# A change to a kernel

A Trainium2 kernel in raw Bass. Each change is traced through the code before it is run; then its result is given, and at the end why.

## The inputs

The reference program's inputs, by name, type and shape:

~~~text
x: float32 [32, 112, 512]
ctx_2048: float32 [32, 375, 512]
mask_Bx1xSxS2_ff0: float32 [32, 1, 112, 375]
L0_xattn_Wq: float32 [512, 512]
L0_xattn_bq: float32 [512]
L0_xattn_Wk: float32 [512, 128]
L0_xattn_bk: float32 [128]
L0_xattn_Wv: float32 [512, 128]
L0_xattn_bv: float32 [128]
L0_xattn_Wo: float32 [512, 512]
L0_xattn_bo: float32 [512]
L0_xattn_gamma: float32 [512]
L0_xattn_beta: float32 [512]
L1_xattn_Wq: float32 [512, 512]
L1_xattn_bq: float32 [512]
L1_xattn_Wk: float32 [512, 128]
L1_xattn_bk: float32 [128]
L1_xattn_Wv: float32 [512, 128]
L1_xattn_bv: float32 [128]
L1_xattn_Wo: float32 [512, 512]
L1_xattn_bo: float32 [512]
L1_xattn_gamma: float32 [512]
L1_xattn_beta: float32 [512]
~~~

## The kernel

This version passes the check below.

~~~python
import concourse.bass as bass
from concourse import mybir
from contextlib import ExitStack
F32 = mybir.dt.float32
BF16 = mybir.dt.bfloat16
U32 = mybir.dt.uint32
I32 = mybir.dt.int32
ALU = mybir.AluOpType
ACT = mybir.ActivationFunctionType
AX_X = mybir.AxisListType.X
B, S, S2, D = 32, 112, 375, 512
NH, NKV, HD = 32, 8, 16
NG = NH // NKV
LAYERS = 2
P = 128
DC = D // P
KC = 3
KCS = S2 // KC
GL = NG * S
SCALE = float(HD) ** -0.5
EPS = 1e-6
LOWEST = -3.0e38
TERMS = [(0, 0), (0, 1), (1, 0), (1, 1), (0, 2), (2, 0)]
NT = len(TERMS)
KT = NT * HD
PARTS = 3
KM = KT + PARTS
MLOADS = 4
MROW = B * S * S2 // (MLOADS * KCS)
assert MROW * MLOADS * KCS == B * S * S2
PIECES = 12
HALF = PIECES // 2
NPV = PIECES // 2
RING = 6
HEADS_AT = [0, 0, 0, 2, 3, 4, 4, 3, 3, 5, 5, 3]
VALUES_AT = [2, 4, 7, 8, 10]
HEAD0 = [sum(HEADS_AT[:k]) for k in range(PIECES + 1)]
HH = NH // 2
NSTACK = 2 * NT
assert KCS * KC == S2 and HEAD0[-1] == NH and KM <= P and HEAD0[8] == HH
def units(L, i):
    main = i if L == 0 else i - 1
    ahead = i - 1 if L == 0 else i + 1
    post = ahead - 1
    proj = main + 1
    return main, ahead, post, proj
def exists(L, i):
    if i is None:
        return True, True, True, True
    return tuple(0 <= b < B for b in units(L, i))
def need(eng, sem, value):
    if isinstance(value, int) and value <= 0:
        return
    eng.wait_ge(sem, value)
def piece(k):
    half, chunk, pair = k // HALF, (k % HALF) // 2, k % 2
    return chunk, [4 * half + 2 * pair + j for j in range(2)]
def cross_attention_two_layers(nc, xT_d, x_d, ctxT_d, mask_d, mflat_d, W, out):
    with ExitStack() as ctx:
        def sb(name, shape, dt=F32):
            return ctx.enter_context(nc.sbuf_tensor(name, shape, dt))
        def ps(name, shape, dt=F32):
            return ctx.enter_context(nc.psum_tensor(name, shape, dt))
        def sem(name):
            return ctx.enter_context(nc.semaphore(name))
        def per_layer(make, name, *a):
            return [make(f"{name}{L}", *a) for L in range(LAYERS)]
        wq = per_layer(sb, "wq", [P, DC, NG, P])
        wk = per_layer(sb, "wk", [P, DC, P])
        wv = per_layer(sb, "wv", [P, DC, P])
        wo = per_layer(sb, "wo", [P, NG, D])
        bq = per_layer(sb, "bq", [P, NG])
        bqs = per_layer(sb, "bqs", [P, NG])
        bk = per_layer(sb, "bk", [P, 1])
        bv = per_layer(sb, "bv", [KCS, P])
        bo = per_layer(sb, "bo", [S, D])
        gamma = per_layer(sb, "gamma", [S, D])
        beta = per_layer(sb, "beta", [S, D])
        ident = sb("ident", [P, P])
        ident4 = sb("ident4", [S, NG, S])
        negident = sb("negident", [S, S], BF16)
        neghalf = sb("neghalf", [S, 1])
        zero = sb("zero", [S, 1])
        pause = sb("pause", [S, 1])
        mcols = sb("mcols", [KCS, MLOADS])
        mcol = sb("mcol", [KCS, 1])
        mrow = sb("mrow", [1, 2])
        mflag = sb("mflag", [1, 1], I32)
        ctxT = per_layer(sb, "ctxT", [P, DC, S2])
        xT = per_layer(sb, "xT", [P, DC, S])
        xin = sb("xin", [S, D])
        mask = per_layer(sb, "mask", [S, S2])
        qf = sb("qf", [P, GL])
        qr = sb("qr", [P, GL])
        qp = sb("qp", [P, PARTS, GL], BF16)
        kf = sb("kf", [P, S2])
        kr = sb("kr", [P, S2])
        kp = per_layer(sb, "kp", [P, PARTS, S2], BF16)
        qs = per_layer(sb, "qs", [P, NKV, GL], BF16)
        ks = per_layer(sb, "ks", [P, NKV, S2], BF16)
        vs = per_layer(sb, "vs", [KCS, KC, NKV, HD, 2])
        scratch = sb("scratch", [S, S2])
        mx = per_layer(sb, "mx", [S, NH])
        mr = sb("mr", [S, HH])
        mp = sb("mp", [S, PARTS, HH], BF16)
        mT = sb("mT", [PARTS * HH, S], BF16)
        probs = sb("probs", [KCS, RING, 2, GL])
        mbits = probs[:, :, :, :].rearrange("p a b c -> p (a b c)").bitcast(U32)
        oraw = [sb(f"oraw{h}", [P, GL]) for h in range(2)]
        oc = sb("oc", [P, GL])
        osum = sb("osum", [P, GL])
        orec = sb("orec", [P, GL])
        on = sb("on", [P, GL])
        res = per_layer(sb, "res", [S, D])
        tsum = sb("tsum", [S, D])
        stats = sb("stats", [S, 6])
        mv = sb("mv", [S, 2])
        veps = sb("veps", [S, 1])
        rstd = sb("rstd", [S, 1])
        zg = sb("zg", [S, D])
        y = per_layer(sb, "y", [S, D])
        sc = [ps(f"sc{h}", [P, 2, 512]) for h in range(2)]
        ms = [ps(f"ms{h}", [P, 512]) for h in range(2)]
        pv = ps("pv", [P, 512])
        job = ps("job", [P, 512])
        w_in = sem("w_in")
        mf_in = [sem(f"mf_in{n}") for n in range(2)]
        consts = sem("consts")
        ids = sem("ids")
        idd = sem("idd")
        flag_col = sem("flag_col")
        flag_row = sem("flag_row")
        flag_ok = sem("flag_ok")
        ctx_in = per_layer(sem, "ctx_in")
        mask_in = per_layer(sem, "mask_in")
        xT_in = sem("xT_in")
        x_in = sem("x_in")
        k_ps = per_layer(sem, "k_ps")
        v_ps = per_layer(sem, "v_ps")
        q_ps = per_layer(sem, "q_ps")
        o_ps = per_layer(sem, "o_ps")
        t_ps = sem("t_ps")
        mt_ps = per_layer(sem, "mt_ps")
        k_evac = per_layer(sem, "k_evac")
        q_evac = per_layer(sem, "q_evac")
        k_p1 = per_layer(sem, "k_p1")
        k_r = per_layer(sem, "k_r")
        k_p2 = per_layer(sem, "k_p2")
        k_p3 = per_layer(sem, "k_p3")
        q_p1 = per_layer(sem, "q_p1")
        q_r = per_layer(sem, "q_r")
        q_p2 = per_layer(sem, "q_p2")
        q_p3 = per_layer(sem, "q_p3")
        v_ready = per_layer(sem, "v_ready")
        xT_ready = sem("xT_ready")
        stack = [[sem(f"stack{L}{h}") for h in range(2)] for L in range(LAYERS)]
        m_rows = [[sem(f"m_rows{L}{h}") for h in range(2)] for L in range(LAYERS)]
        ms_ps = per_layer(sem, "ms_ps")
        m_masked = per_layer(sem, "m_masked")
        max_done = per_layer(sem, "max_done")
        m_part = per_layer(sem, "m_part")
        mt_evac = per_layer(sem, "mt_evac")
        sc_ps = per_layer(sem, "sc_ps")
        exp_done = per_layer(sem, "exp_done")
        pv_ps = per_layer(sem, "pv_ps")
        pv_evac = [[sem(f"pv_evac{L}{h}") for h in range(2)] for L in range(LAYERS)]
        o_in = per_layer(sem, "o_in")
        sum_in = per_layer(sem, "sum_in")
        o_rec = per_layer(sem, "o_rec")
        on_ready = per_layer(sem, "on_ready")
        res_ready = per_layer(sem, "res_ready")
        o_evac = per_layer(sem, "o_evac")
        ln = per_layer(sem, "ln")
        rs_ready = per_layer(sem, "rs_ready")
        zg_ready = per_layer(sem, "zg_ready")
        y_ready = per_layer(sem, "y_ready")
        out_done = sem("out_done")
        NW = 10 * LAYERS
        block = ctx.enter_context(nc.Block())
        @block.sync
        def _(sp):
            def load_ctx(L, b):
                sp.dma_start(ctxT[L][:, :, :].rearrange("p a b -> p (a b)"), ctxT_d[b]).then_inc(ctx_in[L], 16)
            def load_mask(L, b):
                sp.dma_start(mask[L][:, :], mask_d[b]).then_inc(mask_in[L], 16)
            def load_xT(b):
                sp.dma_start(xT[0][:, :, :].rearrange("p a b -> p (a b)"), xT_d[b]).then_inc(xT_in, 16)
            def load_x(b):
                sp.dma_start(xin[:, :], x_d[b]).then_inc(x_in, 16)
            def stack_terms(L, h, dst, src, which, of=range(PARTS)):
                for t, parts in enumerate(TERMS):
                    if parts[which] not in of:
                        continue
                    sp.dma_start(dst[HD * t:HD * t + HD, 4 * h:4 * h + 4, :].rearrange("d g n -> d (g n)"),
                                 src[64 * h:64 * h + 64, parts[which], :]).then_inc(stack[L][h], 16)
            def max_rows(L, h, count):
                sp.wait_ge(mt_evac[L], count)
                sp.dma_start(qs[L][KT:KM, 4 * h:4 * h + 4, :].rearrange("p g n -> p (g n)"), mT[:, :])\
                  .then_inc(m_rows[L][h], 16)
            def outputs(L, h, count):
                sp.wait_ge(pv_evac[L][h], count)
                sp.dma_start(osum[64 * h:64 * h + 64, :], oraw[h][1::2, :]).then_inc(sum_in[L], 16)
                sp.dma_start(oc[64 * h:64 * h + 64, :], oraw[h][0::2, :]).then_inc(o_in[L], 16)
            def slot(L, i, has):
                main, ahead, post, proj = units(L, i)
                m_ok, a_ok, p_ok, j_ok = has
                O = 1 - L
                def count(value):
                    return value if isinstance(value, int) else sp.snap(value)
                mains, projs, aheads = count(main), count(proj), count(ahead)
                projs1, aheads1 = count(proj + 1), count(ahead + 1)
                main_half2 = count(2 * main + 2)
                ahead_half1 = count(2 * ahead + 1)
                post_scores = count(PIECES * ahead)
                normalized = count(2 * ahead)
                queries_proj, queries_ahead = count(2 * proj + 2), count(2 * ahead + 2)
                if a_ok:
                    sp.wait_ge(q_p3[O], queries_ahead)
                    stack_terms(O, 0, qs[O], qp, 0, of=(2,))
                if p_ok:
                    outputs(O, 1, aheads)
                if a_ok:
                    need(sp, sc_ps[O], post_scores)
                    load_mask(O, aheads)
                    stack_terms(O, 1, ks[O], kp[O], 1)
                if m_ok:
                    max_rows(L, 1, main_half2)
                if a_ok:
                    stack_terms(O, 1, qs[O], qp, 0)
                if L == 0 and j_ok:
                    need(sp, q_ps[0], projs)
                    load_xT(projs)
                if L == 0 and m_ok:
                    need(sp, res_ready[0], mains)
                    load_x(mains)
                if a_ok and not (isinstance(ahead, int) and ahead + 1 >= B):
                    sp.wait_ge(v_ps[O], aheads1)
                    load_ctx(O, aheads1)
                if m_ok:
                    if p_ok:
                        sp.wait_ge(on_ready[O], normalized)
                    outputs(L, 0, projs)
                if a_ok:
                    max_rows(O, 0, ahead_half1)
                if p_ok and O == 1:
                    sp.wait_ge(y_ready[1], aheads)
                    sp.dma_start(out[post], y[1][:, :]).then_inc(out_done, 16)
                if j_ok:
                    sp.wait_ge(k_p3[L], projs1)
                    stack_terms(L, 0, ks[L], kp[L], 1)
                    sp.wait_ge(q_p1[L], queries_proj)
                    stack_terms(L, 0, qs[L], qp, 0, of=(0,))
                    sp.wait_ge(q_p2[L], queries_proj)
                    stack_terms(L, 0, qs[L], qp, 0, of=(1,))
            def load_rows(L):
                for dst, key in ((bv, "bv"), (bo, "bo"), (gamma, "gamma"), (beta, "beta")):
                    n = dst[L].shape[0]
                    sp.dma_start(dst[L][:, :], W[L][key].to_broadcast([n, dst[L].shape[1]])).then_inc(w_in, 16)
            for L in range(LAYERS):
                sp.dma_start(wk[L][:, :, :].rearrange("p a b -> p (a b)"), W[L]["Wk"]).then_inc(w_in, 16)
                load_ctx(L, 0)
                sp.dma_start(wq[L][:, :, :, :].rearrange("p a b c -> p (a b c)"), W[L]["Wq"]).then_inc(w_in, 16)
                sp.dma_start(wv[L][:, :, :].rearrange("p a b -> p (a b)"), W[L]["Wv"]).then_inc(w_in, 16)
                sp.dma_start(wo[L][:, :, :].rearrange("p a b -> p (a b)"), W[L]["Wo"]).then_inc(w_in, 16)
                sp.dma_start(bq[L][:, :], W[L]["bq"]).then_inc(w_in, 16)
                sp.dma_start(bk[L][:, :], W[L]["bk"]).then_inc(w_in, 16)
                load_rows(L)
            for n in range(MLOADS):
                need(sp, flag_col, n - 1)
                sp.dma_start(mbits[:, MROW * (n % 2):MROW * (n % 2 + 1)], mflat_d[n]).then_inc(mf_in[n % 2], 16)
            sp.wait_ge(consts, 1)
            run(sp, slot)
            sp.wait_ge(out_done, 16 * B)
        @block.gpsimd
        def _(pool):
            nc.gpsimd.memset(ident[:, :], 0.0).then_inc(ids, 1)
            nc.gpsimd.memset(ident4[:, :, :], 0.0).then_inc(ids, 1)
            nc.gpsimd.memset(negident[:, :], 0.0).then_inc(ids, 1)
            nc.gpsimd.memset(zero[:, :], 0.0).then_inc(ids, 1)
            nc.gpsimd.memset(neghalf[:, :], -0.5).then_inc(ids, 1)
            pool.wait_ge(ids, 5)
            nc.gpsimd.affine_select(out=ident[:, :], in_=ident[:, :], compare_op=ALU.not_equal, fill=1.0,
                                    base=0, pattern=[[-1, P]], channel_multiplier=1).then_inc(idd, 1)
            nc.gpsimd.affine_select(out=ident4[:, :, :], in_=ident4[:, :, :], compare_op=ALU.not_equal, fill=1.0,
                                    base=0, pattern=[[0, NG], [-1, S]], channel_multiplier=1).then_inc(idd, 1)
            nc.gpsimd.affine_select(out=negident[:, :], in_=negident[:, :], compare_op=ALU.not_equal, fill=-1.0,
                                    base=0, pattern=[[-1, S]], channel_multiplier=1).then_inc(idd, 1)
            def slot(L, i, has):
                main, ahead, post, proj = units(L, i)
                m_ok, a_ok, p_ok, j_ok = has
                O = 1 - L
                def max_parts(U, h, b):
                    cols = mx[U][:, HH * h:HH * h + HH]
                    done = 4 * (2 * b + h)
                    pool.wait_ge(max_done[U], NH * b + HH * (h + 1))
                    if h == 1:
                        pool.wait_ge(mt_ps[U], 2 * b + 1)
                    elif m_ok:
                        pool.wait_ge(mt_ps[L], 2 * main + 2)
                    nc.gpsimd.tensor_tensor(mp[:, 0, :], cols, zero[:, :].to_broadcast([S, HH]), ALU.add).then_inc(m_part[U], 1)
                    pool.wait_ge(m_part[U], done + 1)
                    nc.gpsimd.tensor_tensor(mr[:, :], cols, mp[:, 0, :], ALU.subtract).then_inc(m_part[U], 1)
                    pool.wait_ge(m_part[U], done + 2)
                    nc.gpsimd.tensor_tensor(mp[:, 1, :], mr[:, :], zero[:, :].to_broadcast([S, HH]), ALU.add).then_inc(m_part[U], 1)
                    pool.wait_ge(m_part[U], done + 3)
                    nc.gpsimd.tensor_tensor(mp[:, 2, :], mr[:, :], mp[:, 1, :], ALU.subtract)\
                      .then_inc(m_part[U], 1)
                if m_ok:
                    max_parts(L, 1, main)
                if p_ok and O == 0:
                    pool.wait_ge(x_in, 16 * (post + 1))
                    need(pool, o_evac[0], post)
                    nc.gpsimd.tensor_tensor(res[0][:, :], xin[:, :], bo[0][:, :], ALU.add).then_inc(res_ready[0], 1)
                if p_ok:
                    for h in range(2):
                        cols = slice(GL // 2 * h, GL // 2 * (h + 1))
                        if h == 0:
                            pool.wait_ge(o_in[O], 32 * (post + 1))
                        pool.wait_ge(o_rec[O], 4 * post + 2 * h + 2)
                        nc.gpsimd.tensor_tensor(on[:, cols], oc[:, cols], orec[:, cols], ALU.mult)\
                          .then_inc(on_ready[O], 1)
                if j_ok:
                    pool.wait_ge(k_p1[L], proj + 1)
                    nc.gpsimd.tensor_tensor(kr[:, :], kf[:, :], kp[L][:, 0, :], ALU.subtract).then_inc(k_r[L], 1)
                    pool.wait_ge(k_p2[L], proj + 1)
                    nc.gpsimd.tensor_tensor(kp[L][:, 2, :], kr[:, :], kp[L][:, 1, :], ALU.subtract).then_inc(k_p3[L], 1)
                if p_ok:
                    pool.wait_ge(ln[O], 3 * (post + 1))
                    nc.gpsimd.tensor_tensor(rstd[:, :], veps[:, :], neghalf[:, :], ALU.pow).then_inc(rs_ready[O], 1)
                if a_ok:
                    max_parts(O, 0, ahead)
                if a_ok and O == 1:
                    pool.wait_ge(y_ready[0], ahead + 1)
                    need(pool, o_evac[1], ahead)
                    nc.gpsimd.tensor_tensor(res[1][:, :], y[0][:, :], bo[1][:, :], ALU.add).then_inc(res_ready[1], 1)
                if j_ok:
                    for h in range(2):
                        cols = slice(GL // 2 * h, GL // 2 * (h + 1))
                        pool.wait_ge(q_p1[L], 2 * proj + h + 1)
                        nc.gpsimd.tensor_tensor(qr[:, cols], qf[:, cols], qp[:, 0, cols], ALU.subtract)\
                          .then_inc(q_r[L], 1)
                    for h in range(2):
                        cols = slice(GL // 2 * h, GL // 2 * (h + 1))
                        pool.wait_ge(q_p2[L], 2 * proj + h + 1)
                        nc.gpsimd.tensor_tensor(qp[:, 2, cols], qr[:, cols], qp[:, 1, cols], ALU.subtract)\
                          .then_inc(q_p3[L], 1)
            pool.wait_ge(w_in, 16 * NW)
            run(pool, slot)
        @block.scalar
        def _(act):
            def slot(L, i, has):
                main, ahead, post, proj = units(L, i)
                m_ok, a_ok, p_ok, j_ok = has
                O = 1 - L
                def exp(k):
                    if not m_ok:
                        return
                    act.wait_ge(sc_ps[L], PIECES * main + k + 1)
                    if k >= RING:
                        act.wait_ge(pv_ps[L], NPV * main + (k - RING) // 2 + 1)
                    elif p_ok:
                        act.wait_ge(pv_ps[O], NPV * post + (PIECES - RING + k) // 2 + 1)
                    nc.scalar.activation(probs[:, k % RING, :, :], sc[k % 2][0:KCS, :, 0:GL], ACT.Exp)\
                      .then_inc(exp_done[L], 1)
                def pv_out(U, h, b, before):
                    act.wait_ge(pv_ps[U], NPV * b + 3 * (h + 1))
                    if before is not None:
                        act.wait_ge(sum_in[before[0]], 32 * (before[1] + 1))
                        act.wait_ge(o_in[before[0]], 32 * (before[1] + 1))
                    nc.scalar.copy(oraw[h][:, :], pv[:, 0:GL]).then_inc(pv_evac[U][h], 1)
                def m_out(U, h, b, rows):
                    act.wait_ge(mt_ps[U], 2 * b + h + 1)
                    if rows is not None:
                        need(act, m_rows[rows[0]][1 - h], 16 * rows[1])
                    nc.scalar.copy(mT[:, :], job[0:PARTS * HH, 0:S]).then_inc(mt_evac[U], 1)
                for k in range(PIECES):
                    if k == 9 and p_ok and O == 0:
                        act.wait_ge(t_ps, post + 1)
                        need(act, q_ps[1], post)
                        nc.scalar.copy(xT[1][:, :, :].rearrange("p a b -> p (a b)"), job[:, 0:GL])\
                          .then_inc(xT_ready, 1)
                    if k == 0 and p_ok:
                        first, last = isinstance(main, int) and main < 1, isinstance(main, int) and main > B
                        pv_out(O, 1, post, (O, post - 1) if last else None if first else (L, main - 1))
                    if k == 4 and j_ok:
                        act.wait_ge(k_ps[L], proj + 1)
                        if a_ok:
                            act.wait_ge(k_r[O], ahead + 1)
                        if m_ok:
                            act.wait_ge(stack[L][0], 16 * NSTACK * (main + 1))
                            act.wait_ge(stack[L][1], 16 * NSTACK * (main + 1))
                        nc.scalar.activation(kf[:, :], job[:, 0:S2], ACT.Identity, bias=bk[L][:, 0:1])\
                          .then_inc(k_evac[L], 1)
                        act.wait_ge(k_evac[L], proj + 1)
                        nc.scalar.copy(kp[L][:, 0, :], kf[:, :]).then_inc(k_p1[L], 1)
                    exp(k)
                    if k == 2 and m_ok:
                        m_out(L, 1, main, (L, main + 1))
                    if k == 5 and j_ok:
                        act.wait_ge(k_r[L], proj + 1)
                        nc.scalar.copy(kp[L][:, 1, :], kr[:, :]).then_inc(k_p2[L], 1)
                    if k == 7 and m_ok:
                        pv_out(L, 0, main, (O, post) if p_ok else None)
                    if k == 8 and a_ok:
                        m_out(O, 0, ahead, (L, main + 1) if m_ok else None)
                    if k == 10 and j_ok:
                        act.wait_ge(q_ps[L], proj + 1)
                        if a_ok:
                            act.wait_ge(q_r[O], 2 * (ahead + 1))
                            act.wait_ge(stack[O][0], 16 * NSTACK * (ahead + 1))
                            act.wait_ge(stack[O][1], 16 * NSTACK * (ahead + 1))
                        for c in range(NG):
                            nc.scalar.activation(qf[:, S * c:S * c + S], job[:, S * c:S * c + S], ACT.Identity,
                                                 bias=bqs[L][:, c:c + 1], scale=SCALE).then_inc(q_evac[L], 1)
                        for h in range(2):
                            cols = slice(GL // 2 * h, GL // 2 * (h + 1))
                            act.wait_ge(q_evac[L], NG * proj + 2 * h + 2)
                            nc.scalar.copy(qp[:, 0, cols], qf[:, cols]).then_inc(q_p1[L], 1)
                if j_ok:
                    for h in range(2):
                        cols = slice(GL // 2 * h, GL // 2 * (h + 1))
                        act.wait_ge(q_r[L], 2 * proj + h + 1)
                        nc.scalar.copy(qp[:, 1, cols], qr[:, cols]).then_inc(q_p2[L], 1)
            act.wait_ge(w_in, 16 * NW)
            act.wait_ge(consts, 1 + LAYERS)
            run(act, slot)
        @block.vector
        def _(dve):
            for L in range(LAYERS):
                nc.vector.memset(qs[L][:, :, :].bitcast(U32), 0)
                nc.vector.memset(ks[L][:, :, :], 1.0)
                last = nc.vector.memset(vs[L][:, :, :, :, 1], 1.0)
            last.then_inc(consts, 1)
            dve.wait_ge(w_in, 16 * NW)
            for L in range(LAYERS):
                nc.vector.tensor_scalar(bqs[L][:, :], bq[L][:, :], SCALE, None, ALU.mult).then_inc(consts, 1)
            for n in range(MLOADS):
                dve.wait_ge(mf_in[n % 2], 16 * (n // 2 + 1))
                nc.vector.tensor_reduce(mcols[:, n:n + 1], mbits[:, MROW * (n % 2):MROW * (n % 2 + 1)], AX_X, ALU.max).then_inc(flag_col, 1)
            dve.wait_ge(flag_col, MLOADS)
            nc.vector.tensor_reduce(mcol[:, :], mcols[:, :], AX_X, ALU.max).then_inc(flag_col, 1)
            dve.wait_ge(flag_row, 1)
            nc.vector.tensor_reduce(mrow[:, 0:1], job[0:1, 0:KCS], AX_X, ALU.max).then_inc(flag_ok, 1)
            dve.wait_ge(flag_ok, 1)
            nc.vector.tensor_scalar(mflag[:, :], mrow[:, 0:1], 0.0, None, ALU.is_gt).then_inc(flag_ok, 1)
            def slots(masked):
                def slot(L, i, has):
                    main, ahead, post, proj = units(L, i)
                    m_ok, a_ok, p_ok, j_ok = has
                    O = 1 - L
                    def maximum(hh):
                        dve.wait_ge(ms_ps[O], NH * ahead + hh + 1)
                        if masked:
                            nc.vector.tensor_tensor(scratch[:, :], ms[hh % 2][0:S, 0:S2], mask[O][:, :], ALU.add)\
                              .then_inc(m_masked[O], 1)
                            dve.wait_ge(m_masked[O], NH * ahead + hh + 1)
                            nc.vector.tensor_reduce(mx[O][:, hh:hh + 1], scratch[:, :], AX_X, ALU.max)\
                              .then_inc(max_done[O], 1)
                            dve.wait_ge(max_done[O], NH * ahead + hh + 1)
                        else:
                            nc.vector.tensor_reduce(mx[O][:, hh:hh + 1], ms[hh % 2][0:S, 0:S2], AX_X, ALU.max)\
                              .then_inc(max_done[O], 1)
                    def reciprocal(n):
                        if n == 0:
                            dve.wait_ge(sum_in[O], 32 * (post + 1))
                        nc.vector.reciprocal(orec[:, S * n:S * n + S], osum[:, S * n:S * n + S])\
                          .then_inc(o_rec[O], 1)
                    def statistics():
                        dve.wait_ge(o_evac[O], post + 1)
                        nc.vector.bn_stats(stats[:, :], tsum[:, :]).then_inc(ln[O], 1)
                    def deviation():
                        dve.wait_ge(ln[O], 3 * post + 1)
                        nc.vector.memset(pause[:, :], 0.0)
                        nc.vector.bn_aggr(mv[:, :], stats[:, :]).then_inc(ln[O], 1)
                        dve.wait_ge(ln[O], 3 * post + 2)
                        nc.vector.tensor_scalar(veps[:, :], mv[:, 1:2], EPS, None, ALU.add).then_inc(ln[O], 1)
                    def result_rows():
                        dve.wait_ge(rs_ready[O], post + 1)
                        dve.wait_ge(zg_ready[O], post + 1)
                        if O == 1:
                            need(dve, out_done, 16 * post)
                        else:
                            need(dve, t_ps, post)
                            need(dve, res_ready[1], post)
                        nc.vector.scalar_tensor_tensor(out=y[O][:, :], in0=zg[:, :], scalar=rstd[:, 0:1], in1=beta[O][:, :],
                                                       op0=ALU.mult, op1=ALU.add).then_inc(y_ready[O], 1)
                    for k in range(PIECES):
                        if k == 2 and a_ok:
                            dve.wait_ge(v_ps[O], ahead + 1)
                            if p_ok:
                                dve.wait_ge(pv_ps[O], NPV * (post + 1))
                            nc.vector.tensor_tensor(
                                vs[O][:, :, :, :, 0], job[0:KCS, 0:KC * P].rearrange("p (c g d) -> p c g d", c=KC, d=HD),
                                bv[O][:, :].rearrange("p (g d) -> p g d", d=HD).unsqueeze(1)
                                .to_broadcast([KCS, KC, NKV, HD]), ALU.add).then_inc(v_ready[O], 1)
                        if k == 7 and p_ok:
                            dve.wait_ge(o_ps[O], post + 1)
                            dve.wait_ge(res_ready[O], post + 1)
                            nc.vector.tensor_tensor(tsum[:, :], job[0:S, 0:D], res[O][:, :], ALU.add)\
                              .then_inc(o_evac[O], 1)
                        if a_ok:
                            if k == (3 if masked else 7):
                                dve.wait_ge(mask_in[O], 16 * (ahead + 1))
                        for hh in range(HEAD0[k], HEAD0[k + 1]):
                            if a_ok:
                                maximum(hh)
                            step = hh - HEAD0[k]
                            if k in (3, 4) and p_ok and step < 2:
                                reciprocal(2 * (k - 3) + step)
                            if k == 7 and p_ok and step == 0:
                                statistics()
                            if k == 7 and p_ok and step == 1:
                                deviation()
                            if k == 8 and p_ok and step == 0:
                                result_rows()
                        if k == 7 and p_ok:
                            nc.vector.scalar_tensor_tensor(out=zg[:, :], in0=tsum[:, :], scalar=mv[:, 0:1], in1=gamma[O][:, :],
                                                           op0=ALU.subtract, op1=ALU.mult).then_inc(zg_ready[O], 1)
                return slot
            dve.wait_ge(flag_ok, 2)
            any_mask = dve.value_load(mflag[0:1, 0:1], min_val=0, max_val=1)
            with dve.If(any_mask == 0):
                run(dve, slots(False))
            with dve.Else():
                run(dve, slots(True))
        @block.tensor
        def _(pe):
            def slots(masked):
                def slot(L, i, has):
                    main, ahead, post, proj = units(L, i)
                    m_ok, a_ok, p_ok, j_ok = has
                    O = 1 - L
                    job_free = [(q_evac[O], NG * (ahead + 1)) if a_ok else (mt_evac[L], 2 * main + 1) if m_ok else None]
                    def take_job_bank():
                        if job_free[0] is not None:
                            pe.wait_ge(*job_free[0])
                    def scores(k):
                        chunk, groups = piece(k)
                        if k == 0 or k == HALF:
                            pe.wait_ge(m_rows[L][k // HALF], 16 * (main + 1))
                        if k >= 2:
                            pe.wait_ge(exp_done[L], PIECES * main + k - 1)
                        elif p_ok:
                            pe.wait_ge(exp_done[O], PIECES * post + PIECES - 1 + k)
                        rows = slice(KCS * chunk, KCS * chunk + KCS)
                        for j, g in enumerate(groups):
                            last = nc.tensor.matmul(sc[k % 2][0:KCS, j, 0:GL], ks[L][0:KM, g, rows], qs[L][0:KM, g, :],
                                                    start=True, stop=not masked)
                            if masked:
                                last = nc.tensor.matmul(sc[k % 2][0:KCS, j, 0:GL], mask[L][:, rows],
                                                        ident4[:, :, :].rearrange("p c l -> p (c l)"),
                                                        start=False, stop=True)
                        last.then_inc(sc_ps[L], 1)
                    def maximum(hh):
                        if hh % HH == 0:
                            pe.wait_ge(stack[O][hh // HH], 16 * NSTACK * (ahead + 1))
                        if hh >= 2:
                            pe.wait_ge(max_done[O], NH * ahead + hh - 1)
                        elif m_ok:
                            pe.wait_ge(max_done[L], NH * main + NH - 1 + hh)
                        g, c = hh // NG, hh % NG
                        nc.tensor.matmul(ms[hh % 2][0:S, 0:S2], qs[O][0:KT, g, S * c:S * c + S], ks[O][0:KT, g, :],
                                         start=True, stop=True).then_inc(ms_ps[O], 1)
                    def values(U, q, b, before):
                        half, chunk = q // KC, q % KC
                        pe.wait_ge(exp_done[U], PIECES * b + 2 * q + 2)
                        if q == 0:
                            pe.wait_ge(v_ready[U], b + 1)
                            if before is not None:
                                pe.wait_ge(pv_evac[before[0]][1], before[1] + 1)
                        if q == KC:
                            pe.wait_ge(pv_evac[U][0], b + 1)
                        for j in range(4):
                            last = nc.tensor.matmul(pv[32 * j:32 * j + 32, 0:GL], vs[U][:, chunk, 4 * half + j, :, :].rearrange("s d two -> s (d two)"),
                                                    probs[:, (2 * q + j // 2) % RING, j % 2, :],
                                                    start=(chunk == 0), stop=(chunk == KC - 1))
                        last.then_inc(pv_ps[U], 1)
                    def max_columns(U, h, b):
                        take_job_bank()
                        pe.wait_ge(m_part[U], 4 * (2 * b + h + 1))
                        nc.tensor.matmul(job[0:PARTS * HH, 0:S], mp[:, :, :].rearrange("p a b -> p (a b)"), negident[:, :],
                                         start=True, stop=True).then_inc(mt_ps[U], 1)
                        job_free[0] = (mt_evac[U], 2 * b + h + 1)
                    def project_values(chunks):
                        if 0 in chunks:
                            take_job_bank()
                            pe.wait_ge(ctx_in[O], 16 * (ahead + 1))
                        for c in chunks:
                            for t in range(DC):
                                last = nc.tensor.matmul(job[0:KCS, P * c:P * c + P], ctxT[O][:, t, KCS * c:KCS * c + KCS],
                                                        wv[O][:, t, :], start=(t == 0), stop=(t == DC - 1))
                        if KC - 1 in chunks:
                            last.then_inc(v_ps[O], 1)
                            job_free[0] = (v_ready[O], ahead + 1)
                    def project_keys(chunks):
                        if 0 in chunks:
                            take_job_bank()
                            pe.wait_ge(ctx_in[L], 16 * (proj + 1))
                        for t in chunks:
                            last = nc.tensor.matmul(job[:, 0:S2], wk[L][:, t, :], ctxT[L][:, t, :],
                                                    start=(t == 0), stop=(t == DC - 1))
                        if DC - 1 in chunks:
                            last.then_inc(k_ps[L], 1)
                            job_free[0] = (k_evac[L], proj + 1)
                    def project_outputs(heads):
                        if 0 in heads:
                            take_job_bank()
                            pe.wait_ge(on_ready[O], 2 * post + 1)
                        if 2 in heads:
                            pe.wait_ge(on_ready[O], 2 * post + 2)
                        for c in heads:
                            last = nc.tensor.matmul(job[0:S, 0:D], on[:, S * c:S * c + S], wo[O][:, c, :],
                                                    start=(c == 0), stop=(c == NG - 1))
                        if NG - 1 in heads:
                            last.then_inc(o_ps[O], 1)
                            job_free[0] = (o_evac[O], post + 1)
                    def transpose_rows():
                        take_job_bank()
                        pe.wait_ge(y_ready[0], post + 1)
                        for t in range(DC):
                            last = nc.tensor.transpose(job[:, S * t:S * t + S], y[0][:, P * t:P * t + P], ident[0:S, 0:S])
                        last.then_inc(t_ps, 1)
                        job_free[0] = (xT_ready, post + 1)
                    def project_queries(heads):
                        if 0 in heads:
                            take_job_bank()
                            if L == 0:
                                pe.wait_ge(xT_in, 16 * (proj + 1))
                            else:
                                pe.wait_ge(xT_ready, proj + 1)
                        for c in heads:
                            for t in range(DC):
                                last = nc.tensor.matmul(job[:, S * c:S * c + S], wq[L][:, t, c, :], xT[L][:, t, :],
                                                        start=(t == 0), stop=(t == DC - 1))
                        if NG - 1 in heads:
                            last.then_inc(q_ps[L], 1)
                    for k in range(PIECES):
                        head = iter(range(HEAD0[k], HEAD0[k + 1]) if a_ok else ())
                        def next_maximum(n=1):
                            for hh in [h for _, h in zip(range(n), head)]:
                                maximum(hh)
                        if m_ok:
                            scores(k)
                        next_maximum()
                        if k == 1 and a_ok:
                            project_values((1, 2))
                        if k == 3 and j_ok:
                            project_keys((0, 1))
                        if k == 5 and p_ok:
                            project_outputs((0,))
                        if k == 6 and p_ok:
                            project_outputs((2,))
                        if k == 9 and j_ok:
                            project_queries((0,))
                        if k == 10 and j_ok:
                            project_queries((2,))
                        next_maximum()
                        if k == 0 and p_ok:
                            values(O, NPV - 1, post, None)
                        if k in VALUES_AT and m_ok:
                            values(L, VALUES_AT.index(k), main, (O, post) if p_ok else None)
                        next_maximum()
                        if k == 0 and a_ok:
                            project_values((0,))
                        if k == 2 and m_ok:
                            max_columns(L, 1, main)
                        if k == 3 and j_ok:
                            project_keys((2, 3))
                        if k == 5 and p_ok:
                            project_outputs((1,))
                        if k == 6 and p_ok:
                            project_outputs((3,))
                        if k == 8 and a_ok:
                            max_columns(O, 0, ahead)
                        if k == 9 and j_ok:
                            project_queries((1,))
                        if k == 10 and j_ok:
                            project_queries((3,))
                        next_maximum(NH)
                        if k == 8 and p_ok and O == 0:
                            transpose_rows()
                return slot
            pe.wait_ge(idd, 3)
            pe.wait_ge(w_in, 16 * NW)
            pe.wait_ge(flag_col, MLOADS + 1)
            nc.tensor.transpose(job[0:1, 0:KCS], mcol[:, :], ident[0:KCS, 0:KCS]).then_inc(flag_row, 1)
            pe.wait_ge(flag_ok, 2)
            any_mask = pe.value_load(mflag[0:1, 0:1], min_val=0, max_val=1)
            with pe.If(any_mask == 0):
                run(pe, slots(False))
            with pe.Else():
                run(pe, slots(True))
def run(eng, slot):
    FIRST, STEADY, LAST = -1, 3, B - 2
    for i in range(FIRST, STEADY):
        for L in range(LAYERS):
            slot(L, i, exists(L, i))
    with eng.Fori(STEADY, LAST) as i:
        for L in range(LAYERS):
            slot(L, i, exists(L, None))
    for i in range(LAST, B + 2):
        for L in range(LAYERS):
            slot(L, i, exists(L, i))
def kernel(**inputs):
    import numpy as np
    import concourse.bacc as bacc
    from concourse.bass_utils import run_bass_kernel_spmd
    nc = bacc.Bacc("TRN2", target_bir_lowering=False, num_devices=1)
    arrays = {}
    def put(name, a):
        a = np.ascontiguousarray(a)
        arrays["in_" + name] = a
        return nc.dram_tensor("in_" + name, a.shape, mybir.dt.from_np(a.dtype), kind="ExternalInput").ap()
    x = np.asarray(inputs["x"])
    c = np.asarray(inputs["ctx_2048"])
    m = np.asarray(inputs["mask_Bx1xSxS2_ff0"])
    xT_d = put("xT", x.reshape(B, S, DC, P).transpose(0, 3, 2, 1).reshape(B, P, DC * S))
    x_d = put("x", x)
    ctxT_d = put("ctxT", c.reshape(B, S2, DC, P).transpose(0, 3, 2, 1).reshape(B, P, DC * S2))
    mask_d = put("mask", m.reshape(B, S, S2))
    mflat_d = put("mask_bits", m.reshape(MLOADS, KCS, MROW).view(np.uint32))
    W = []
    for L in range(LAYERS):
        w = {k: np.asarray(inputs[f"L{L}_xattn_{k}"])
             for k in ("Wq", "bq", "Wk", "bk", "Wv", "bv", "Wo", "bo", "gamma", "beta")}
        W.append({
            "Wq": put(f"Wq{L}", w["Wq"].reshape(DC, P, 2, 4, NG, HD).transpose(1, 0, 4, 2, 5, 3).reshape(P, DC * D)),
            "Wk": put(f"Wk{L}", w["Wk"].reshape(DC, P, 2, 4, HD).transpose(1, 0, 2, 4, 3).reshape(P, DC * P)),
            "Wv": put(f"Wv{L}", w["Wv"].reshape(DC, P, P).transpose(1, 0, 2).reshape(P, DC * P)),
            "Wo": put(f"Wo{L}", w["Wo"].reshape(NKV, NG, HD, D).transpose(0, 2, 1, 3).reshape(P, NG * D)),
            "bq": put(f"bq{L}", w["bq"].reshape(2, 4, NG, HD).transpose(0, 3, 1, 2).reshape(P, NG)),
            "bk": put(f"bk{L}", w["bk"].reshape(2, 4, HD).transpose(0, 2, 1).reshape(P, 1)),
            "bv": put(f"bv{L}", w["bv"].reshape(1, P)),
            "bo": put(f"bo{L}", w["bo"].reshape(1, D)),
            "gamma": put(f"gamma{L}", w["gamma"].reshape(1, D)),
            "beta": put(f"beta{L}", w["beta"].reshape(1, D)),
        })
    out = nc.dram_tensor("out", (B, S, D), F32, kind="ExternalOutput").ap()
    cross_attention_two_layers(nc, xT_d, x_d, ctxT_d, mask_d, mflat_d, W, out)
    r = run_bass_kernel_spmd(nc, [arrays], core_ids=[0])
    return r.results[0]["out"]
~~~

## The check

Each version is built for the chip and then run in the instruction-level simulator with its race detector on. The run must end, and the outputs must be finite and agree with the reference within bounds. A version can fail by a data race, a semaphore race, a deadlock, NaN or inf, wrong values, a read of memory that it has not written, or a refusal by the build. The simulator fills memory that was never written with NaN and refuses most reads of bytes that still belong to an earlier tile.

## Change 1, to the kernel above

~~~diff
--- before.py
+++ after.py
@@ -32,6 +32,7 @@
 HALF = PIECES // 2
 NPV = PIECES // 2
 RING = 6
+MSB = 4
 HEADS_AT = [0, 0, 0, 2, 3, 4, 4, 3, 3, 5, 5, 3]
 VALUES_AT = [2, 4, 7, 8, 10]
 HEAD0 = [sum(HEADS_AT[:k]) for k in range(PIECES + 1)]
@@ -119,8 +120,8 @@
         rstd = sb("rstd", [S, 1])
         zg = sb("zg", [S, D])
         y = per_layer(sb, "y", [S, D])
-        sc = [ps(f"sc{h}", [P, 2, 512]) for h in range(2)]
-        ms = [ps(f"ms{h}", [P, 512]) for h in range(2)]
+        sc = ps("sc", [P, 2, 512])
+        ms = [ps(f"ms{h}", [P, 512]) for h in range(MSB)]
         pv = ps("pv", [P, 512])
         job = ps("job", [P, 512])
         w_in = sem("w_in")
@@ -360,7 +361,7 @@
                         act.wait_ge(pv_ps[L], NPV * main + (k - RING) // 2 + 1)
                     elif p_ok:
                         act.wait_ge(pv_ps[O], NPV * post + (PIECES - RING + k) // 2 + 1)
-                    nc.scalar.activation(probs[:, k % RING, :, :], sc[k % 2][0:KCS, :, 0:GL], ACT.Exp)\
+                    nc.scalar.activation(probs[:, k % RING, :, :], sc[0:KCS, :, 0:GL], ACT.Exp)\
                       .then_inc(exp_done[L], 1)
                 def pv_out(U, h, b, before):
                     act.wait_ge(pv_ps[U], NPV * b + 3 * (h + 1))
@@ -451,14 +452,14 @@
                     def maximum(hh):
                         dve.wait_ge(ms_ps[O], NH * ahead + hh + 1)
                         if masked:
-                            nc.vector.tensor_tensor(scratch[:, :], ms[hh % 2][0:S, 0:S2], mask[O][:, :], ALU.add)\
+                            nc.vector.tensor_tensor(scratch[:, :], ms[hh % MSB][0:S, 0:S2], mask[O][:, :], ALU.add)\
                               .then_inc(m_masked[O], 1)
                             dve.wait_ge(m_masked[O], NH * ahead + hh + 1)
                             nc.vector.tensor_reduce(mx[O][:, hh:hh + 1], scratch[:, :], AX_X, ALU.max)\
                               .then_inc(max_done[O], 1)
                             dve.wait_ge(max_done[O], NH * ahead + hh + 1)
                         else:
-                            nc.vector.tensor_reduce(mx[O][:, hh:hh + 1], ms[hh % 2][0:S, 0:S2], AX_X, ALU.max)\
+                            nc.vector.tensor_reduce(mx[O][:, hh:hh + 1], ms[hh % MSB][0:S, 0:S2], AX_X, ALU.max)\
                               .then_inc(max_done[O], 1)
                     def reciprocal(n):
                         if n == 0:
@@ -538,28 +539,28 @@
                         chunk, groups = piece(k)
                         if k == 0 or k == HALF:
                             pe.wait_ge(m_rows[L][k // HALF], 16 * (main + 1))
-                        if k >= 2:
-                            pe.wait_ge(exp_done[L], PIECES * main + k - 1)
+                        if k >= 1:
+                            pe.wait_ge(exp_done[L], PIECES * main + k)
                         elif p_ok:
-                            pe.wait_ge(exp_done[O], PIECES * post + PIECES - 1 + k)
+                            pe.wait_ge(exp_done[O], PIECES * post + PIECES)
                         rows = slice(KCS * chunk, KCS * chunk + KCS)
                         for j, g in enumerate(groups):
-                            last = nc.tensor.matmul(sc[k % 2][0:KCS, j, 0:GL], ks[L][0:KM, g, rows], qs[L][0:KM, g, :],
+                            last = nc.tensor.matmul(sc[0:KCS, j, 0:GL], ks[L][0:KM, g, rows], qs[L][0:KM, g, :],
                                                     start=True, stop=not masked)
                             if masked:
-                                last = nc.tensor.matmul(sc[k % 2][0:KCS, j, 0:GL], mask[L][:, rows],
+                                last = nc.tensor.matmul(sc[0:KCS, j, 0:GL], mask[L][:, rows],
                                                         ident4[:, :, :].rearrange("p c l -> p (c l)"),
                                                         start=False, stop=True)
                         last.then_inc(sc_ps[L], 1)
                     def maximum(hh):
                         if hh % HH == 0:
                             pe.wait_ge(stack[O][hh // HH], 16 * NSTACK * (ahead + 1))
-                        if hh >= 2:
-                            pe.wait_ge(max_done[O], NH * ahead + hh - 1)
+                        if hh >= MSB:
+                            pe.wait_ge(max_done[O], NH * ahead + hh + 1 - MSB)
                         elif m_ok:
-                            pe.wait_ge(max_done[L], NH * main + NH - 1 + hh)
+                            pe.wait_ge(max_done[L], NH * main + NH + 1 - MSB + hh)
                         g, c = hh // NG, hh % NG
-                        nc.tensor.matmul(ms[hh % 2][0:S, 0:S2], qs[O][0:KT, g, S * c:S * c + S], ks[O][0:KT, g, :],
+                        nc.tensor.matmul(ms[hh % MSB][0:S, 0:S2], qs[O][0:KT, g, S * c:S * c + S], ks[O][0:KT, g, :],
                                          start=True, stop=True).then_inc(ms_ps[O], 1)
                     def values(U, q, b, before):
                         half, chunk = q // KC, q % KC
~~~

### Trace

1. The diff, in order.
 - `MSB = 4` is a new constant.
 - `sc` goes from two `[P, 2, 512]` PSUM tensors to one; `ms` goes from two one-bank tensors to four.
 - The Exp in `exp(k)` reads `sc` without an index.
 - DVE `maximum` indexes `ms[hh % MSB]` in both the masked and unmasked branch.
 - PE `scores`: the `exp_done` waits are tightened; both matmul outputs go to `sc`.
 - PE `maximum`: the `max_done` waits are loosened to a distance of four; the output is `ms[hh % MSB]`.

2. Space and operands. `sc` takes 2 x 2 KiB, which is two banks. `ms` takes four, `pv` one, `job` one: eight banks of eight, as 4 + 2 + 1 + 1 was. Each score matmul writes 448 fp32 in one bank (`sc[0:KCS, j, 0:GL]`), each maximum 375 in one bank, inside the one-bank limit the Trainium skill states in its PSUM page. The Exp source keeps the shape [125, 2, 448]. No `sc[k % 2]` or `ms[hh % 2]` is left over.

3. Is `sc` ever overwritten before its Exp has read it? For k >= 1 the wait is `PIECES * main + k`. Exp of pieces 0..k-1 of this batch gives exactly that count: k=1 asks for 12·main+1 (exp(0) done), k=6 for 12·main+6 (exp(5)), k=11 for 12·main+11 (exp(10)). For k=0 the wait is `exp_done[O]` at 12·post+12, the twelfth Exp of the previous slot's main: slot (0, i) has post = i-2, and slot (1, i-1) has main = i-2; slot (1, i) has post = i, and slot (0, i) has main = i. The counts fit.

4. What of k=0 with `p_ok` false? Slot (0,0) is the first use. Slot (0,1) has main=1, post=-1, hence no wait, and `sc` was last read by exp(11) of layer 0 batch 0. Between them PE runs slot (1,0), where post=0 and `values(O, NPV - 1, post, None)` waits on `exp_done[0]` at 0 + 2·5 + 2 = 12. PE has therefore seen that Exp finish. At the end, slot (1,32) has post=32, also without a wait; slot (0,32) before it has post=30 and its `values` call waits for all twelve Exps of layer 1 batch 30. Both gaps are closed by that line.

5. Does one score buffer create a cycle? Now `scores(k)` needs exp(k-1) and all that ACT does ahead of it, in order.
 - scores(1): exp(0) follows `pv_out(O, 1, post)`, needing `pv_ps[O]` = 6·post+6. That is `values(O, 5)`, issued in piece 0 before scores(1). Its `sum_in`/`o_in` counts come from the preceding slot's `outputs(O, 1)`, early in SP's slot.
 - scores(3): exp(2) needs `pv_ps[O]` 6·post+5, issued in piece 10 of the previous slot.
 - scores(4): exp(3) follows `m_out(L, 1, main)`, needing `max_columns(L, 1, main)` from piece 2. Its job bank waits for `v_ready`, which DVE makes at k=2, before any maximum, from `v_ps` of piece 1.
 - scores(5): exp(4) follows the `kf` activation, needing `k_ps` from `project_keys((2, 3))` in piece 3; `stack[L]` counts come from the preceding slot.

6. Later pieces.
 - scores(7): exp(6) follows the `kp[L][:, 1, :]` copy, needing `k_r`. Pool reaches it after both `on` products, which need reciprocals 0..3; DVE does the last after head 3. PE issues heads 0..4 in pieces 3 and 4, ahead of scores(7). exp(6) also needs `values` q0 of piece 2.
 - scores(9): exp(8) follows `pv_out(L, 0, main)`, needing q2, issued in piece 7; exp(8) needs q1 of piece 4.
 - scores(10): exp(9) follows `m_out(O, 0, ahead)` and, for O=0, the `xT[1]` copy. `max_columns(O, 0, ahead)` and `transpose_rows` are both in piece 8.
 - scores(11): exp(10) needs q2.
 - Next scores(0): exp(11) follows the query block, needing `q_ps` from `project_queries((3,))` in piece 10, and `stack[O]`, which PE's own maximum(16) already required.
 Every producer on PE stands before its consumer in PE order, so no cycle forms.

7. Are the four `ms` banks protected? For hh >= 4 the wait is `NH * ahead + hh + 1 - MSB`: hh=4 asks for 32·ahead+1, head 0 reduced, same bank 0; hh=31 asks for +28, head 27, bank 3 both. For hh < 4 with `m_ok`, the wait is 32·main+29+hh: hh=0 needs head 28 (28 % 4 = 0), hh=3 needs head 31. The previous slot's ahead equals this main, so the count is of the right batch. In the masked branch `max_done` follows `m_masked`, which follows the read of `ms`.

8. Slots without `m_ok`: slot (1,0) has main=-1 and starts heads of batch 1 with no wait, after slot (1,-1) used the banks. In slot (0,0), `max_columns(L, 1, 0)` waits for `m_part[0]` at 8, and Pool produced that only after `max_done[0]` reached 32. At the tail, slot (0,32) is covered by `max_columns` for layer 1 batch 30 in slot (1,31), through the same chain.

9. Did any other buffer lean on the shorter `ms` distance? DVE still reduces in head order after `ms_ps[O]` = 32·ahead+hh+1. `job` handovers use `job_free`, untouched. Restacking `ks[L]` half 0 follows `k_p3`, behind the copy after exp(5), hence after scores(5); restacking `qs[L]` follows exp(10). `mx` reuse lies behind `m_part`. None counts on `ms`.

10. Bank sharing between engines: the Trainium skill's PSUM page warns that two engines on one bank and quadrant collide even at different columns. `sc` is passed PE to ACT and back by `sc_ps` and `exp_done`, each `ms` bank PE to DVE by `ms_ps` and `max_done`; each counter has one incrementing engine, in order. Start flags open each output afresh in its own bank.

11. Weighing: the riskiest access is the unguarded scores(0) in slots (0,1) and (1,32) on the single `sc`, closed by the `exp_done` wait in `values`. The tightened chain costs overlap only. The forecast is a pass.

Verdict before the run: it passes the check (chance of passing: 95 in 100).

### Result

The version passed the check. It also gave the right result on a Trainium2 chip.

## Why change 1 passed

A near version failed with a data race:

~~~text
PsumBankConflict: PSUM bank conflict (core 0): Activation READ(sc) and the earlier PE WRITE(sc) both use PSUM bank 0, partitions 0-31, and nothing orders them: the earlier instruction is PE instruction #69 and engine Activation is only synchronized with PE instructions through #68.
Prior Instruction I-6061 :  PE Matmult out=[dt.float32@sc_set:[[1024, 125], [1, 448]]] in=[dt.bfloat16@qs0_set+896:[[3584, 99], [1, 448]], dt.bfloat16@ks0_set+750:[[3000, 99], [1, 125]]] start_tensor_calc=True stop_tensor_calc=True tile_size=(128, 128) tile_position=(0, 0) 
[cut]
~~~

From that version to this one:

~~~diff
--- before.py
+++ after.py
@@ -540,5 +540,5 @@
                         if k == 0 or k == HALF:
                             pe.wait_ge(m_rows[L][k // HALF], 16 * (main + 1))
-                        if k >= 2:
+                        if k >= 1:
                             pe.wait_ge(exp_done[L], PIECES * main + k)
                         elif p_ok:
~~~

With a single `sc`, `scores(1)` writes both banks that `scores(0)` has just filled and that exp(0) reads. The test `if k >= 1:` with `pe.wait_ge(exp_done[L], PIECES * main + k)` makes piece 1 wait for count 12·main+1, which is exp(0) finished.

The near version kept `if k >= 2:`, so k=1 fell into the `elif p_ok:` branch and waited at most for the previous main's twelfth Exp. Its message fits: the write reads `qs0_set+896` (group 2, since 896 = 2·448) and `ks0_set+750` (2·375, chunk 0). That is group 2 of `piece(1)`, the first matmul of `scores(1)`, into the first bank of `sc`. The Activation read is likely exp(0), synchronized with PE only through #68, likely the last matmul of `scores(0)`.

The other risks are also closed. `scores(0)` waits for count 12·post+12, or, where `p_ok` is false, is the first use of `sc`, in slot (0,0), or stands behind the `exp_done` wait in `values`. The `ms` waits ask for a count that ends in `hh + 1 - MSB` (for the first four heads, on top of the 32 of the previous slot), which is reached when the head that last used the same bank, four heads back, has been reduced.

The deciding rule comes from the message and from the Trainium skill's PSUM page: two engines must not be unordered on one bank and quadrant. The counts come from the code.

The trace in hindsight. The forecast was right. Step 3 decided it: its count for k=1, 12·main+1 with exp(0) done, is exactly the order that the near version lacked.

The recount agrees for the eight banks, for the 12 in slot (1,0)'s `values` wait, for heads 27 and 28 in step 7, and for reciprocal 3 after head 3.

Step 11 named the unguarded `scores(0)` as riskiest; the near run broke at `scores(1)`, which step 3 had closed. The passing run settles in the simulator, for the branch that these inputs take, the doubts about a cycle in steps 5 and 6 and about the boundary slots in steps 4 and 8. The chip run gave the right result. No step rested on left-out lines.

To carry over. When a double-buffered PSUM tensor becomes a single one, recount both the wait value and the branch that selects it: the first piece that now reuses the buffer must wait for the read of the piece just before it.
